# Pacing of the row gathers on the GpSimd queue in the common-case path

A Trainium2 kernel in raw Bass, reviewed for correctness before it was run.

## The reference

~~~python
import numpy as np
import jax
import jax.numpy as jnp
def _softmax(x, axis=-1):
    return jax.nn.softmax(x, axis=axis)
def _gelu(x):
    return jax.nn.gelu(x, approximate=True)
def _silu(x):
    return jax.nn.silu(x)
def _sigmoid(x):
    return jax.nn.sigmoid(x)
def _layernorm(x, axis=-1, eps=1e-05):
    m = jnp.mean(x, axis=axis, keepdims=True)
    v = jnp.var(x, axis=axis, keepdims=True)
    return (x - m) / jnp.sqrt(v + eps)
def _scatter_add(tgt, idx, src, axis=0):
    return tgt.at[idx].add(src)
def _segment_sum(src, seg, n):
    return jax.ops.segment_sum(src, seg, n)
kernel_name = 'mk_gnn_resnorm_d1_gnn_r32_1f46d2'
def setup_inputs(seed: int=0):
    np.random.seed(seed)
    _w = jnp.asarray
    def _rec_inputs():
        import jax
        import jax.numpy as jnp
        _gk = jax.random.key(seed)
        x = -0.0003713 + 1 * jax.random.normal(jax.random.fold_in(_gk, 1), (50000, 128), jnp.float32)
        _s = jax.random.randint(jax.random.fold_in(_gk, 2), (25000,), 0, 50000, jnp.int32)
        _d = jax.random.randint(jax.random.fold_in(_gk, 3), (25000,), 0, 50000, jnp.int32)
        _loop = jnp.arange(50000, dtype=jnp.int32)
        src = jnp.concatenate([_s, _d, _loop])
        dst = jnp.concatenate([_d, _s, _loop])
        _o = jnp.argsort(dst, stable=True)
        src = src[_o]
        dst = dst[_o]
        return (x, src, dst)
    x, src, dst = _rec_inputs()
    def _L0_gnn_setup():
        import jax, jax.numpy as jnp
        import numpy as np
        NUM_NODES = 3125
        NUM_EDGES = 50000
        IN_DIM = 128
        OUT_DIM = 128
        key = jax.random.key(seed)
        k_x, k_e, k_ws, k_bs, k_wn, k_bn = jax.random.split(key, 6)
        bound = 1.0 / np.sqrt(IN_DIM)
        return {'x': jax.random.normal(k_x, (NUM_NODES, IN_DIM), dtype=jnp.float32), 'W_self': jax.random.uniform(k_ws, (OUT_DIM, IN_DIM), jnp.float32, -bound, bound), 'b_self': jax.random.uniform(k_bs, (OUT_DIM,), jnp.float32, -bound, bound), 'W_neigh': jax.random.uniform(k_wn, (OUT_DIM, IN_DIM), jnp.float32, -bound, bound), 'b_neigh': jax.random.uniform(k_bn, (OUT_DIM,), jnp.float32, -bound, bound), 'edge_index': jax.random.randint(k_e, (2, NUM_EDGES), 0, NUM_NODES, dtype=jnp.int64)}
    _L0_gnn_all = _L0_gnn_setup()
    _L0_gnn_in = {k: v for k, v in _L0_gnn_all.items() if k in ('W_self', 'b_self', 'W_neigh', 'b_neigh')}
    del _L0_gnn_all
    return {'x': x, 'src': src, 'dst': dst, 'L0_gnn_W_self': _L0_gnn_in['W_self'], 'L0_gnn_b_self': _L0_gnn_in['b_self'], 'L0_gnn_W_neigh': _L0_gnn_in['W_neigh'], 'L0_gnn_b_neigh': _L0_gnn_in['b_neigh']}
def reference(x, src, dst, L0_gnn_W_self, L0_gnn_b_self, L0_gnn_W_neigh, L0_gnn_b_neigh):
    import jax
    import jax.numpy as jnp
    def _L0_gnn_ref(x, W_self, b_self, W_neigh, b_neigh, edge_index):
        import jax, jax.numpy as jnp
        import numpy as np
        NUM_NODES = 3125
        NUM_EDGES = 50000
        IN_DIM = 128
        OUT_DIM = 128
        h_self = x @ W_self.T + b_self
        src, dst = (edge_index[0], edge_index[1])
        messages = x[src] @ W_neigh.T + b_neigh
        h_neigh = jax.ops.segment_sum(messages, dst, num_segments=x.shape[0])
        return jax.nn.relu(h_self + h_neigh)
    edge_index = jnp.stack([src, dst])
    x = _layernorm(x + _L0_gnn_ref(x, L0_gnn_W_self, L0_gnn_b_self, L0_gnn_W_neigh, L0_gnn_b_neigh, edge_index), axis=-1)
    return x
_drawn_inputs = setup_inputs
def setup_inputs(seed=0):
    import zlib
    import numpy as np
    out = dict(_drawn_inputs(seed))
    spreads = {}
    factors = {}
    for name, (base, spread) in spreads.items():
        noise = np.random.default_rng([zlib.crc32(name.encode()), seed]).standard_normal(out[name].shape)
        drawn = base * np.exp(spread * noise) if base else spread * noise
        out[name] = jnp.asarray(drawn.astype(out[name].dtype))
    for name, factor in factors.items():
        out[name] = (out[name] * factor).astype(out[name].dtype)
    return out
~~~

## The kernel before

This version passed the check below.

Parts that the change does not touch are left out, as marked.

~~~python
import numpy as np
import concourse.bass as bass
from concourse import mybir
from contextlib import ExitStack
FP32 = mybir.dt.float32
BF16 = mybir.dt.bfloat16
INT32 = mybir.dt.int32
ALU = mybir.AluOpType
ACT = mybir.ActivationFunctionType
AXIS_X = mybir.AxisListType.X
P = 128
NODES, DIM, EDGES = 50000, 128, 100000
EPS = 1e-5
EDGE_ROWS = 125
EDGE_COLS = EDGES // EDGE_ROWS
BLOCK = 200
BLOCKS = EDGES // BLOCK
BLOCKS_PER_ROW = EDGE_COLS // BLOCK
TILES = -(-NODES // P)
LAST_ROWS = NODES - (TILES - 1) * P
PACKED = EDGES - NODES
CHUNKS = -(-PACKED // P)
COLUMNS = 4
SPREAD = 99
ENTRIES = SPREAD * COLUMNS
WINDOW = 312
SHIFT_BITS = 8
HIGH_BITS = -(1 << 16)
PAD = 400
NO_NODE = 65535
AT_ONCE = 2
TRIO = 3
TRIOS = -(-TILES // TRIO)
FIRST_TRIOS = SPREAD // TRIO
DEEP = 6
RAMP = 3
PARTS = 3
BIAS_ROWS = (TRIO + 1) * PARTS
SPAN = 192
PAIR = 2
LONGEST = WINDOW - P
LAP = 4096
MARGIN = SPAN
LAPS = -(-NODES // LAP)
DRIFT = 640
TIGHT_DRIFT = 384
END_DRIFT = 192
TIGHT_CHUNKS = 42
END_CHUNKS = 9
RING = 24
GATHER_SEMS = 8
SUM_BANKS = 4
LOAD = 8
GEN_EDGES = 125
GEN_STEPS = EDGES // GEN_EDGES
GEN_ROWS = 125
GEN_TILES = NODES // GEN_ROWS
ZERO_ROWS = 28
SUM_ROWS = 14 * P * ZERO_ROWS
def gnn_kernel(nc, x, src, dst, w_self, b_self, w_neigh, b_neigh, out):
    with ExitStack() as ctx:
        def sb(name, shape, dtype=FP32):
            return ctx.enter_context(nc.sbuf_tensor(name, shape, dtype))
        def sem(name):
            return ctx.enter_context(nc.semaphore(name))
        weights = build_constants(nc, sb, sem, w_self, b_self, w_neigh, b_neigh)
        with ExitStack() as fast:
            build_common_case(nc, fast, weights, x, src, dst, out)
        with ExitStack() as general:
            build_general_case(nc, general, weights, x, src, dst, out)
def drift_of(chunk):
    from_end = min(chunk, CHUNKS - chunk)
    return END_DRIFT if from_end <= END_CHUNKS else TIGHT_DRIFT if from_end <= TIGHT_CHUNKS else DRIFT
def chunks_starting_below(node):
    return 1 + max(c for c in range(CHUNKS) if P * c - drift_of(c) < node)
def whole_pairs(chunks):
    return min(CHUNKS, -(-chunks // PAIR) * PAIR)
def sums_needed(trio):
    return chunks_starting_below(P * TRIO * (trio + 1))
def sums_ahead(trio):
    return whole_pairs(sums_needed(min(trio + (trio >= RAMP), TRIOS - 1)) + PAIR)
def lap_joined_after(lap):
    return chunks_starting_below(lap * LAP)
def lap_read_by(lap):
    return min(TRIOS - 1, (lap * LAP + MARGIN - 1) // (P * TRIO))
def lap_reused_from(lap):
    return -(-((lap + 1) * LAP - DRIFT - SPAN + 1) // P)
class Constants:
    pass
def build_constants(nc, sb, sem, w_self, b_self, w_neigh, b_neigh):
    k = Constants()
    k.column = sb("column", [P, P])
    k.partition = sb("partition", [P, 1])
    k.identity = sb("identity", [P, P])
    k.ones = sb("ones", [P, 1])
    k.eps = sb("eps", [P, 1])
    k.ws = sb("ws", [P, DIM])
    k.wn = sb("wn", [P, DIM])
    k.wsum = sb("wsum", [P, DIM])
    k.ws_t = sb("ws_t", [P, DIM])
    k.wn_t = sb("wn_t", [P, DIM])
    k.wsum_t = sb("wsum_t", [P, DIM])
    k.bn = sb("bn", [P, DIM])
    k.bs_row = sb("bs_row", [1, DIM])
    k.bn_row = sb("bn_row", [1, DIM])
    k.bias_row = sb("bias_row", [1, 2, DIM])
    k.bias_rest = sb("bias_rest", [1, 2, 2, DIM])
    k.bias_part = sb("bias_part", [1, 3, 2, DIM], BF16)
    k.bias = sb("bias", [BIAS_ROWS, TRIO, DIM], BF16)
    k.row0 = sb("row0", [P, P])
    k.is_row0 = sb("is_row0", [P, 1])
    k.needs_general = sb("needs_general", [1, 1], INT32)
    return_sems(k, sem)
    k.inputs = (w_self, b_self, w_neigh, b_neigh)
    return k
def return_sems(k, sem):
    k.iotas = sem("iotas")
    k.weights_landed = sem("weights_landed")
    k.bn_landed = sem("bn_landed")
    k.consts_made = sem("consts_made")
    k.weights_turned = sem("weights_turned")
    k.weights_copied = sem("weights_copied")
    k.parts_made = sem("parts_made")
    k.parts_landed = sem("parts_landed")
def build_common_case(nc, ctx, k, x, src, dst, out):
    def sb(name, shape, dtype=FP32):
        return ctx.enter_context(nc.sbuf_tensor(name, shape, dtype))
    def sem(name):
        return ctx.enter_context(nc.semaphore(name))
    def scratch(name, shape, dtype):
        return nc.dram_tensor(name, shape, dtype, kind="Internal").ap()
    w_self, b_self, w_neigh, b_neigh = k.inputs
    src_padded = scratch("src_padded", (EDGES + PAD, 1), INT32)
    dst_padded = scratch("dst_padded", (EDGES + PAD, 1), INT32)
    degrees_dram = scratch("degrees_dram", (ENTRIES * PARTS, P), BF16)
    edge_src = sb("edge_src", [EDGE_ROWS, EDGE_COLS], INT32)
    edge_dst = sb("edge_dst", [EDGE_ROWS, EDGE_COLS + 1], INT32)
    flag_a = sb("flag_a", [EDGE_ROWS, EDGE_COLS])
    flag_b = sb("flag_b", [EDGE_ROWS, EDGE_COLS])
    pads = sb("pads", [1, 2, PAD], INT32)
    end_dst = sb("end_dst", [1, BLOCKS], INT32)
    end_at = sb("end_at", [1, BLOCKS])
    ends = sb("ends", [1, 2, BLOCKS])
    ones_row = sb("ones_row", [1, P])
    below = [sb(f"below{j}", [SPREAD, BLOCKS]) for j in range(COLUMNS)]
    dst_ahead = sb("dst_ahead", [SPREAD, COLUMNS, BLOCK])
    rank_bound = sb("rank_bound", [SPREAD, COLUMNS])
    limit = sb("limit", [SPREAD, COLUMNS])
    counts = sb("counts", [SPREAD, 2, COLUMNS])
    block = sb("block", [SPREAD, 2, COLUMNS])
    block_index = sb("block_index", [SPREAD, 2, COLUMNS], INT32)
    in_block = sb("in_block", [SPREAD, 2, COLUMNS])
    dst_block = sb("dst_block", [SPREAD, 2, COLUMNS, BLOCK], INT32)
    place = sb("place", [SPREAD, 2, COLUMNS])
    place_index = sb("place_index", [SPREAD, 2, COLUMNS], INT32)
    checks = sb("checks", [P, 4])
    check_sums = sb("check_sums", [1, 4])
    check_all = sb("check_all", [1, 1])
    src_window = sb("src_window", [SPREAD, COLUMNS, WINDOW], INT32)
    dst_window = sb("dst_window", [SPREAD, COLUMNS, WINDOW + 1], INT32)
    tile_dst = sb("tile_dst", [SPREAD, COLUMNS, WINDOW + 1], INT32)
    words = [sb(f"words{i}", [SPREAD, AT_ONCE, WINDOW], INT32) for i in range(2)]
    flag = sb("flag", [SPREAD, AT_ONCE, WINDOW])
    moves = sb("moves", [SPREAD, AT_ONCE, WINDOW], INT32)
    first_dst = sb("first_dst", [SPREAD, COLUMNS])
    pair_field = sb("pair_field", [SPREAD, 2, COLUMNS, P], INT32)
    pair_value = sb("pair_value", [SPREAD, 2, COLUMNS, P])
    chunk_src = sb("chunk_src", [P, ENTRIES], INT32)
    chunk_dst = sb("chunk_dst", [P, ENTRIES])
    first_node = sb("first_node", [P, ENTRIES])
    local = sb("local", [P, ENTRIES])
    carry = sb("carry", [P, ENTRIES])
    offset_all = sb("offset_all", [1, ENTRIES], INT32)
    offsets = sb("offsets", [1, ENTRIES + LOAD], INT32)
    raw_at = sb("raw_at", [SPREAD, WINDOW])
    kept_in_tile = sb("kept_in_tile", [SPREAD, COLUMNS])
    degrees = sb("degrees", [SPREAD, COLUMNS, P], BF16)
    expected = sb("expected", [1, CHUNKS])
    gap = sb("gap", [1, CHUNKS])
    faults = sb("faults", [1, 8])
    unused = sb("unused", [1, CHUNKS])
    columns = sb("columns", [P, SPAN + 2])
    ring = sb("ring", [P, RING, DIM])
    x_in = [sb(f"x_in{i}", [P, TRIO, DIM]) for i in range(DEEP)]
    pick = [sb(f"pick{i}", [P, TRIO, SPAN + 2]) for i in range(DEEP)]
    sums_t = sb("sums_t", [P, LAP + MARGIN])
    x_t = [sb(f"x_t{i}", [P, TRIO, P]) for i in range(2)]
    degrees_t = [sb(f"degrees_t{i}", [BIAS_ROWS, P], BF16) for i in range(DEEP)]
    y = [sb(f"y{i}", [P, TRIO, DIM]) for i in range(DEEP)]
    stats = [sb(f"stats{i}", [P, TRIO, 6]) for i in range(DEEP)]
    mean_var = [sb(f"mean_var{i}", [P, TRIO, 2]) for i in range(DEEP)]
    std = [sb(f"std{i}", [P, TRIO]) for i in range(DEEP)]
    rstd = [sb(f"rstd{i}", [P, TRIO]) for i in range(DEEP)]
    minus_mean = [sb(f"minus_mean{i}", [P, TRIO]) for i in range(DEEP)]
    result = [sb(f"result{i}", [P, TRIO, DIM]) for i in range(DEEP)]
    bank = [ctx.enter_context(nc.psum_tensor(f"bank{i}", [P, 512], FP32)) for i in range(8)]
    sum_bank, xt_bank, h_bank, list_bank = bank[0:4], bank[4], bank[5:7], bank[7]
    ends_bank = bank[0:2]
    edges_landed = sem("edges_landed")
    next_landed = sem("next_landed")
    next_set = sem("next_set")
    pads_set = sem("pads_set")
    padded_stored = sem("padded_stored")
    ends_landed = sem("ends_landed")
    ends_known = sem("ends_known")
    ends_spread = sem("ends_spread")
    blocks_found = sem("blocks_found")
    block_landed = [sem(f"block_landed{i}") for i in range(2 * COLUMNS)]
    places_found = sem("places_found")
    window_landed = [sem(f"window_landed{i}") for i in range(COLUMNS)]
    tile_window_landed = [sem(f"tile_window_landed{i}") for i in range(COLUMNS)]
    fields_done = sem("fields_done")
    fields_turned = sem("fields_turned")
    chunks_known = sem("chunks_known")
    firsts_spread = sem("firsts_spread")
    offsets_known = sem("offsets_known")
    locals_known = sem("locals_known")
    degrees_done = sem("degrees_done")
    degrees_stored = sem("degrees_stored")
    dve_order = sem("dve_order")
    checks_done = sem("checks_done")
    checks_summed = sem("checks_summed")
    gathered = [sem(f"gathered{i}") for i in range(GATHER_SEMS)]
    sums_cleared = sem("sums_cleared")
    x_landed = [sem(f"x_landed{i}") for i in range(DEEP)]
    degrees_landed = [sem(f"degrees_landed{i}") for i in range(DEEP)]
    pick_built = sem("pick_built")
    chunks_summed = sem("chunks_summed")
    sums_placed = sem("sums_placed")
    laps_joined = sem("laps_joined")
    laps_cleared = sem("laps_cleared")
    xt_turned = sem("xt_turned")
    xt_copied = sem("xt_copied")
    h_done = sem("h_done")
    y_done = sem("y_done")
    stats_done = sem("stats_done")
    mean_var_done = sem("mean_var_done")
    std_done = sem("std_done")
    rstd_done = sem("rstd_done")
    norm_ready = sem("norm_ready")
    result_done = sem("result_done")
    stored = [sem(f"stored{i}") for i in range(DEEP)]
    def tiles_of(tau):
        return (1, LAST_ROWS) if tau == TRIOS - 1 else (TRIO, P)
    def chunks_of(tau):
        return range(tau * TRIO, min(tau * TRIO + TRIO, CHUNKS))
    def rows_of(dram, tau):
        tiles, rows = tiles_of(tau)
        first = tau * TRIO * P
        return dram[first:first + (tiles - 1) * P + rows, :].rearrange("(t p) d -> p t d", t=tiles)
    def gathers_upto(tau):
        return 16 * (TRIO * (tau // GATHER_SEMS) + len(chunks_of(tau)))
    joined_at = {(lap * LAP) // (P * TRIO): lap for lap in range(1, LAPS)}
    cleared_at = {lap_read_by(lap): lap for lap in range(LAPS - 1)}
    with nc.Block() as block_:
        @block_.sync
        def _(sp):
            sp.dma_start(end_dst[:], dst.rearrange("(b e) -> b e", e=BLOCK)[:, BLOCK - 1:BLOCK].rearrange("b o -> o b"),
                         allow_slow_non_contiguous=True).then_inc(ends_landed, 16)
            for padded, edges in ((dst_padded, dst), (src_padded, src)):
                sp.dma_start(padded[0:EDGES, :].rearrange("(p e) o -> p (e o)", p=EDGE_ROWS),
                             edges.rearrange("(p e) -> p e", p=EDGE_ROWS)).then_inc(padded_stored, 16)
            sp.wait_ge(pads_set, 2)
            for a, padded in enumerate((src_padded, dst_padded)):
                sp.dma_start(padded[EDGES:EDGES + PAD, :].rearrange("e o -> o e"), pads[:, a, :]).then_inc(padded_stored, 16)
            sp.dma_start(k.ws[:], w_self).then_inc(k.weights_landed, 16)
            sp.dma_start(k.wn[:], w_neigh).then_inc(k.weights_landed, 16)
            sp.dma_start(k.bs_row[:], b_self.rearrange("(a d) -> a d", a=1)).then_inc(k.weights_landed, 16)
            sp.dma_start(k.bn_row[:], b_neigh.rearrange("(a d) -> a d", a=1)).then_inc(k.weights_landed, 16)
            sp.dma_start(k.bn[:], b_neigh.rearrange("(a d) -> a d", a=1).partition_broadcast(P)).then_inc(k.bn_landed, 16)
            def load_x(tau):
                if tau >= DEEP:
                    sp.wait_ge(y_done, tau - DEEP + 1)
                sp.dma_start(x_in[tau % DEEP][0:tiles_of(tau)[1], 0:tiles_of(tau)[0], :], rows_of(x, tau)).then_inc(x_landed[tau % DEEP], 16)
            def load_degrees(tau):
                tiles, _ = tiles_of(tau)
                if tau >= DEEP:
                    sp.wait_ge(h_done, tau - DEEP + 1)
                sp.dma_start(degrees_t[tau % DEEP][0:tiles * PARTS, :],
                             degrees_dram[tau * TRIO * PARTS:(tau * TRIO + tiles) * PARTS, :]).then_inc(degrees_landed[tau % DEEP], 16)
            def store_degrees(part, j0, j1):
                sp.wait_ge(degrees_done, part)
                for j in range(j0, j1):
                    sp.dma_start(degrees_dram[j * SPREAD * PARTS:(j + 1) * SPREAD * PARTS, :].rearrange("(p a) n -> p a n", a=PARTS),
                                 degrees[:, j, :].unsqueeze(1).to_broadcast([SPREAD, PARTS, P])).then_inc(degrees_stored, 16)
                sp.wait_ge(degrees_stored, 16 * j1)
            def load_edges():
                sp.dma_start(edge_src[:], src.rearrange("(p e) -> p e", p=EDGE_ROWS)).then_inc(edges_landed, 16)
                sp.dma_start(edge_dst[:, 0:EDGE_COLS], dst.rearrange("(p e) -> p e", p=EDGE_ROWS)).then_inc(edges_landed, 16)
                sp.wait_ge(next_set, 1)
                sp.dma_start(edge_dst[0:EDGE_ROWS - 1, EDGE_COLS:EDGE_COLS + 1],
                             dst.rearrange("(p e) -> p e", p=EDGE_ROWS)[1:EDGE_ROWS, 0:1],
                             allow_slow_non_contiguous=True).then_inc(next_landed, 16)
            def store(tau):
                tiles, rows = tiles_of(tau)
                sp.wait_ge(result_done, tau + 1)
                sp.dma_start(rows_of(out, tau), result[tau % DEEP][0:rows, 0:tiles, :]).then_inc(stored[tau % DEEP], 16)
            sp.wait_ge(k.parts_made, 3)
            sp.wait_ge(window_landed[0], 32)
            for q in range(TRIO):
                sp.dma_start(k.bias[q * PARTS:(q + 1) * PARTS, q, :], k.bias_part[:, :, 0, :]).then_inc(k.parts_landed, 16)
                sp.dma_start(k.bias[TRIO * PARTS:BIAS_ROWS, q, :], k.bias_part[:, :, 1, :]).then_inc(k.parts_landed, 16)
            for tau in range(DEEP):
                load_x(tau)
            store_degrees(1, 0, 1)
            for tau in range(DEEP):
                load_degrees(tau)
            for tau in range(DEEP, TRIOS + DEEP + 2):
                if tau == FIRST_TRIOS:
                    store_degrees(2, 1, 2)
                if tau == FIRST_TRIOS + DEEP:
                    load_edges()
                if tau == 2 * FIRST_TRIOS:
                    store_degrees(3, 2, COLUMNS)
                if tau < TRIOS:
                    load_x(tau)
                    load_degrees(tau)
                if tau >= DEEP + 2:
                    store(tau - DEEP - 2)
            for i in range(DEEP):
                sp.wait_ge(stored[i], 16 * len(range(i, TRIOS, DEEP)))
        @block_.gpsimd
        def _(pool):
            def iota(out_, pattern, multiplier, base=0):
                return nc.gpsimd.iota(out_, pattern, base=base, channel_multiplier=multiplier, allow_small_or_imprecise_dtypes=True)
            iota(end_at[:], [[BLOCK, BLOCKS]], 0, BLOCK - 1).then_inc(k.iotas, 1)
            iota(limit[:], [[P * SPREAD, COLUMNS]], P).then_inc(k.iotas, 1)
            iota(k.column[:], [[1, P]], 0).then_inc(k.iotas, 1)
            iota(k.partition[:], [[1, 1]], 1).then_inc(k.iotas, 1)
            iota(raw_at[:], [[1, WINDOW]], 0).then_inc(k.iotas, 1)
            iota(columns[:], [[1, SPAN + 2]], 0).then_inc(k.iotas, 1)
            iota(expected[:], [[P, CHUNKS]], 0).then_inc(k.iotas, 1)
            nc.gpsimd.memset(sums_t[:, 0:MARGIN], 0.0).then_inc(sums_cleared, 1)
            nc.gpsimd.memset(sums_t[:, LAP:LAP + MARGIN], 0.0).then_inc(sums_cleared, 1)
            def load_blocks(a, js):
                for j in js:
                    nc.gpsimd.indirect_dma_start(dst_block[:, a, j, :], None, dst.rearrange("(b e) -> b e", e=BLOCK),
                                                 bass.IndirectOffsetOnAxis(ap=block_index[:, a, j:j + 1], axis=0)
                                                 ).then_inc(block_landed[a * COLUMNS + j], 16)
            def load_windows(js):
                for j in js:
                    for mine, padded in ((dst_window, dst_padded), (src_window, src_padded)):
                        nc.gpsimd.indirect_dma_start(mine[:, j, :], None, padded,
                                                     bass.IndirectOffsetOnAxis(ap=place_index[:, 0, j:j + 1], axis=0)
                                                     ).then_inc(window_landed[j], 16)
            def load_tile_windows(js):
                for j in js:
                    nc.gpsimd.indirect_dma_start(tile_dst[:, j, :], None, dst_padded,
                                                 bass.IndirectOffsetOnAxis(ap=place_index[:, 1, j:j + 1], axis=0)
                                                 ).then_inc(tile_window_landed[j], 16)
            pool.wait_ge(blocks_found, 1)
            load_blocks(0, [0])
            pool.wait_ge(blocks_found, 2)
            load_blocks(0, range(1, COLUMNS))
            pool.wait_ge(blocks_found, 3)
            load_blocks(1, [0])
            pool.wait_ge(padded_stored, 64)
            pool.wait_ge(places_found, 1)
            load_windows([0])
            load_blocks(1, range(1, COLUMNS))
            pool.wait_ge(places_found, 2)
            load_windows(range(1, COLUMNS))
            pool.wait_ge(places_found, 3)
            load_tile_windows(range(COLUMNS))
            def gather(c):
                tau = c // TRIO
                if c % TRIO == 0 and tau >= GATHER_SEMS:
                    pool.wait_ge(gathered[tau % GATHER_SEMS], gathers_upto(tau - GATHER_SEMS))
                if c >= RING:
                    pool.wait_ge(chunks_summed, c - RING + 1)
                nc.gpsimd.indirect_dma_start(ring[:, c % RING, :], None, x,
                                             bass.IndirectOffsetOnAxis(ap=chunk_src[:, c:c + 1], axis=0)
                                             ).then_inc(gathered[tau % GATHER_SEMS], 16)
            pool.wait_ge(chunks_known, 1)
            for c in range(SPREAD):
                gather(c)
            pool.wait_ge(chunks_known, 3)
            for c in range(SPREAD, 2 * SPREAD):
                gather(c)
            pool.wait_ge(chunks_known, 5)
            for c in range(2 * SPREAD, CHUNKS):
                gather(c)
        @block_.vector
        def _(dve):
            chain = [0]
            def link(ins):
                chain[0] += 1
                ins.then_inc(dve_order, 1)
                dve.wait_ge(dve_order, chain[0])
            v = nc.vector
            v.memset(pads[:, 0, :], 0).then_inc(pads_set, 1)
            v.memset(pads[:, 1, :], NODES).then_inc(pads_set, 1)
            v.memset(edge_dst[:, EDGE_COLS:EDGE_COLS + 1], NO_NODE).then_inc(next_set, 1)
            v.memset(ones_row[:], 1.0)
            dve.wait_ge(k.iotas, 4)
            v.tensor_scalar(k.identity[:], k.column[:], k.partition[:, 0:1], None, ALU.is_equal).then_inc(k.consts_made, 1)
            link(v.tensor_scalar(k.is_row0[:], k.partition[:], 0.0, None, ALU.is_equal))
            v.tensor_scalar(k.row0[:], k.column[:], 0.0, k.is_row0[:, 0:1], ALU.mult, ALU.add)
            dve.wait_ge(ends_landed, 16)
            v.tensor_tensor(ends[:, 0, :], end_at[:], end_dst[:], ALU.subtract).then_inc(ends_known, 1)
            v.tensor_copy(ends[:, 1, :], end_dst[:]).then_inc(ends_known, 1)
            v.memset(k.ones[:], 1.0)
            v.memset(k.eps[:], EPS)
            v.memset(checks[:], 0.0)
            for i in range(DEEP):
                v.memset(degrees_t[i][:], 1.0)
            link(v.memset(k.bias[:], 0.0))
            def find_blocks(a, j0, j1):
                for j in range(j0, j1):
                    ins = v.tensor_scalar(below[j][:], ends_bank[a][0:SPREAD, 0:BLOCKS],
                                          limit[:, j:j + 1], 0.0, (ALU.is_le, ALU.is_lt)[a], ALU.add, accum_out=counts[:, a, j:j + 1])
                link(ins)
                link(v.tensor_scalar(block[:, a, j0:j1], counts[:, a, j0:j1], float(BLOCKS - 1), None, ALU.min))
                v.tensor_copy(block_index[:, a, j0:j1], block[:, a, j0:j1]).then_inc(blocks_found, 1)
            def find_rank_places(j0, j1):
                for j in range(j0, j1):
                    dve.wait_ge(block_landed[j], 16)
                v.tensor_tensor(dst_ahead[:, j0:j1, :], dst_block[:, 0, j0:j1, :],
                                raw_at[:, 0:BLOCK].unsqueeze(1).to_broadcast([SPREAD, j1 - j0, BLOCK]), ALU.subtract)
                link(v.scalar_tensor_tensor(rank_bound[:, j0:j1], block[:, 0, j0:j1], float(BLOCK), limit[:, j0:j1], ALU.mult, ALU.subtract))
                for j in range(j0, j1):
                    ins = v.tensor_scalar(below[j][:, 0:BLOCK], dst_ahead[:, j, :], rank_bound[:, j:j + 1], 0.0,
                                          ALU.is_ge, ALU.add, accum_out=in_block[:, 0, j:j + 1])
                link(ins)
                link(v.scalar_tensor_tensor(place[:, 0, j0:j1], block[:, 0, j0:j1], float(BLOCK), in_block[:, 0, j0:j1], ALU.mult, ALU.add))
                v.tensor_scalar(place_index[:, 0, j0:j1], place[:, 0, j0:j1], -1.0, None, ALU.add).then_inc(places_found, 1)
            def find_tile_places(j0, j1):
                for j in range(j0, j1):
                    dve.wait_ge(block_landed[COLUMNS + j], 16)
                    ins = v.tensor_scalar(below[j][:, 0:BLOCK], dst_block[:, 1, j, :], limit[:, j:j + 1], 0.0,
                                          ALU.is_lt, ALU.add, accum_out=in_block[:, 1, j:j + 1])
                link(ins)
                link(v.scalar_tensor_tensor(place[:, 1, j0:j1], block[:, 1, j0:j1], float(BLOCK), in_block[:, 1, j0:j1], ALU.mult, ALU.add))
                v.tensor_copy(place_index[:, 1, j0:j1], place[:, 1, j0:j1]).then_inc(places_found, 1)
            dve.wait_ge(k.iotas, 7)
            dve.wait_ge(ends_spread, 1)
            find_blocks(0, 0, 1)
            find_blocks(0, 1, COLUMNS)
            dve.wait_ge(ends_spread, 2)
            find_blocks(1, 0, COLUMNS)
            find_rank_places(0, 1)
            def pack_start(j0, j1):
                js, at = slice(j0, j1), slice(0, j1 - j0)
                for j in range(j0, j1):
                    dve.wait_ge(window_landed[j], 32)
                v.tensor_tensor(flag[:, at, :], dst_window[:, js, 1:WINDOW + 1], dst_window[:, js, 0:WINDOW], ALU.is_equal)
                link(v.tensor_copy(first_dst[:, js], dst_window[:, js, 0]))
                for j in range(j0, j1):
                    ins = v.scalar_tensor_tensor(moves[:, j - j0, :], dst_window[:, j, 0:WINDOW], first_dst[:, j:j + 1], flag[:, j - j0, :],
                                                 ALU.subtract, ALU.mult)
                link(ins)
                link(v.scalar_tensor_tensor(words[1][:, at, :], src_window[:, js, :], 16, moves[:, at, :],
                                            ALU.logical_shift_left, ALU.bitwise_or))
            def shift_select(j0, j1, bit):
                js = slice(0, j1 - j0)
                step = 1 << bit
                old, new = 1 - bit % 2, bit % 2
                put = min(WINDOW, P + (1 << SHIFT_BITS) - 2 * step)
                read = min(WINDOW, put + step)
                link(v.tensor_scalar(moves[:, js, 0:read], words[old][:, js, 0:read], 31 - bit, 31,
                                     ALU.logical_shift_left, ALU.arith_shift_right))
                link(v.scalar_tensor_tensor(words[new][:, js, 0:put], moves[:, js, 0:put], -1, words[old][:, js, 0:put],
                                            ALU.bitwise_xor, ALU.bitwise_and))
            def shift_move(j0, j1, bit):
                js = slice(0, j1 - j0)
                step = 1 << bit
                old, new = 1 - bit % 2, bit % 2
                put = min(WINDOW, P + (1 << SHIFT_BITS) - 2 * step)
                read = min(WINDOW, put + step)
                link(v.copy_predicated(words[new][:, js, 0:read - step], moves[:, js, step:read], words[old][:, js, step:read]))
            def pack_bits(j0, j1, bits):
                for bit in bits:
                    shift_select(j0, j1, bit)
                    shift_move(j0, j1, bit)
            def pack_end(j0, j1):
                js, at = slice(j0, j1), slice(0, j1 - j0)
                final = words[1 - SHIFT_BITS % 2]
                v.tensor_scalar(pair_field[:, 0, js, :], final[:, at, 0:P], 16, None, ALU.logical_shift_right)
                link(v.tensor_scalar(pair_field[:, 1, js, :], final[:, at, 0:P], 0xFFFF, None, ALU.bitwise_and))
                for j in range(j0, j1):
                    v.tensor_scalar(pair_value[:, 1, j, :], pair_field[:, 1, j, :], first_dst[:, j:j + 1], None, ALU.add)
                v.tensor_copy(pair_value[:, 0, js, :], pair_field[:, 0, js, :]).then_inc(fields_done, 1)
            def degrees_start(j0, j1):
                js, at = slice(j0, j1), slice(0, j1 - j0)
                for j in range(j0, j1):
                    dve.wait_ge(tile_window_landed[j], 16)
                v.tensor_tensor(flag[:, at, :], tile_dst[:, js, 1:WINDOW + 1], tile_dst[:, js, 0:WINDOW], ALU.not_equal)
                for j in range(j0, j1):
                    ins = v.scalar_tensor_tensor(moves[:, j - j0, :], tile_dst[:, j, 0:WINDOW], limit[:, j:j + 1], raw_at[:], ALU.subtract, ALU.subtract)
                link(ins)
                link(v.scalar_tensor_tensor(words[1][:, at, :], moves[:, at, :], -1.0, flag[:, at, :], ALU.mult, ALU.mult))
            def degrees_bits(j0, j1, bits):
                pack_bits(j0, j1, bits)
            def degrees_end(j0, j1):
                js = slice(j0, j1)
                at = slice(0, j1 - j0)
                final = words[1 - SHIFT_BITS % 2]
                v.reduce_max(kept_in_tile[:, js], final[:, at, 0:P], AXIS_X)
                v.tensor_copy(degrees[:, js, 0:1], final[:, at, 0:1])
                link(v.tensor_tensor(degrees[:, js, 1:P], final[:, at, 1:P], final[:, at, 0:P - 1], ALU.subtract))
                dve.sem_inc(degrees_done, 1)
            def spread_lists(part, c0, c1):
                r0, r1 = max(c0 - 1, 0), c1 - 1
                dve.wait_ge(firsts_spread, part)
                link(v.tensor_copy(first_node[:, c0:c1], list_bank[:, 0:c1 - c0]))
                v.tensor_copy(offset_all[:, c0:c1], first_node[0:1, c0:c1])
                v.tensor_tensor(carry[:, r0:r1], chunk_dst[:, r0:r1], first_node[:, r0 + 1:r1 + 1], ALU.is_equal)
                link(v.tensor_tensor(local[:, c0:c1], chunk_dst[:, c0:c1], first_node[:, c0:c1], ALU.subtract))
                link(v.scalar_tensor_tensor(local[:, r0:r1], carry[:, r0:r1], float(SPAN), local[:, r0:r1], ALU.mult, ALU.max))
                v.tensor_scalar(offsets[:, c0:c1], offset_all[:, c0:c1], LAP - 1, None, ALU.bitwise_and).then_inc(offsets_known, 1)
            dve.wait_ge(k.weights_landed, 64)
            v.tensor_tensor(k.wsum[:], k.ws[:], k.wn[:], ALU.add).then_inc(k.consts_made, 1)
            v.tensor_copy(k.bias_row[:, 0, :], k.bn_row[:])
            link(v.tensor_tensor(k.bias_row[:, 1, :], k.bs_row[:], k.bn_row[:], ALU.add))
            v.tensor_copy(k.bias_part[:, 0, :, :], k.bias_row[:]).then_inc(k.parts_made, 1)
            dve.wait_ge(k.parts_made, 1)
            link(v.tensor_tensor(k.bias_rest[:, 0, :, :], k.bias_row[:], k.bias_part[:, 0, :, :], ALU.subtract))
            v.tensor_copy(k.bias_part[:, 1, :, :], k.bias_rest[:, 0, :, :]).then_inc(k.parts_made, 1)
            dve.wait_ge(k.parts_made, 2)
            link(v.tensor_tensor(k.bias_rest[:, 1, :, :], k.bias_rest[:, 0, :, :], k.bias_part[:, 1, :, :], ALU.subtract))
            v.tensor_copy(k.bias_part[:, 2, :, :], k.bias_rest[:, 1, :, :]).then_inc(k.parts_made, 1)
# ... lines 522 to 838 left out
def build_general_case(nc, ctx, k, x, src, dst, out):
    ROW = DIM + 4
    def sb(name, shape, dtype=FP32):
        return ctx.enter_context(nc.sbuf_tensor(name, shape, dtype))
    def sem(name):
        return ctx.enter_context(nc.semaphore(name))
    sums_dram = nc.dram_tensor("sums_dram", (SUM_ROWS, ROW), FP32, kind="Internal").ap()
# ... lines 846 to 873 left out
    totals_bank = ctx.enter_context(nc.psum_tensor("totals_bank", [P, 512], FP32))
    turn_bank = ctx.enter_context(nc.psum_tensor("turn_bank", [P, 512], FP32))
    h_bank = ctx.enter_context(nc.psum_tensor("gen_h_bank", [P, 512], FP32))
# ... lines 877 to 898 left out
    EDGE_LINKS = 9
    TILE_LINKS = 5
# ... lines 901 to 908 left out
    with nc.Block() as block:
        @block.sync
        def _(sp):
# ... lines 912 to 930 left out
            only_if_needed(sp, program)
        @block.gpsimd
        def _(pool):
            def program(pool):
                pool.wait_ge(zeroed, 16 * (SUM_ROWS // (P * ZERO_ROWS)))
                with pool.Fori(0, GEN_STEPS, 1) as s:
                    pool.wait_ge(step_landed, s * 48 + 48)
                    pool.sem_inc(rows_wanted, 1)
                    nc.gpsimd.indirect_dma_start(rows[:, 0:DIM], None, x,
                                                 bass.IndirectOffsetOnAxis(ap=src_own[:, 0:1], axis=0)).then_inc(rows_landed, 16)
                    pool.wait_ge(target_done, s + 1)
                    pool.wait_ge(totals_copied, s + 1)
                    pool.sem_inc(adds_wanted, 1)
                    nc.gpsimd.indirect_dma_start(sums_dram, bass.IndirectOffsetOnAxis(ap=target[:, 0:1], axis=0), totals[:], None,
                                                 compute_op=ALU.add).then_inc(added, 16)
            only_if_needed(pool, program)
# ... lines 947 to 1027 left out
INPUTS = ["x", "src", "dst", "L0_gnn_W_self", "L0_gnn_b_self", "L0_gnn_W_neigh", "L0_gnn_b_neigh"]
def kernel(**inputs):
# ... lines 1030 to 1033 left out
    for name in INPUTS:
        a = np.ascontiguousarray(inputs[name])
        arrays[f"in_{name}"] = a
        args.append(nc.dram_tensor(f"in_{name}", a.shape, mybir.dt.from_np(a.dtype), kind="ExternalInput").ap())
    out = nc.dram_tensor("out", (NODES, DIM), FP32, kind="ExternalOutput").ap()
# ... lines 1039 to 1042 left out
~~~

## The change

The change spaces out the 391 indirect gathers that GpSimd issues to fill the ring of neighbour rows. Before each gather the Pool engine clears a small dummy tile, `spacer`, of 96 fp32 columns, so that descriptor generation is paced and the other DMA traffic gets a more even share. No result depends on the contents of `spacer`, and the gathers, their waits and their increments stay as they were.

~~~diff
--- before.py
+++ after.py
@@ -47,8 +47,9 @@
 END_DRIFT = 192
 TIGHT_CHUNKS = 42
 END_CHUNKS = 9
 RING = 24
+SPACING = 96
 GATHER_SEMS = 8
 SUM_BANKS = 4
 LOAD = 8
 GEN_EDGES = 125
@@ -180,8 +181,9 @@
     faults = sb("faults", [1, 8])
     unused = sb("unused", [1, CHUNKS])
     columns = sb("columns", [P, SPAN + 2])
     ring = sb("ring", [P, RING, DIM])
+    spacer = sb("spacer", [P, SPACING])
     x_in = [sb(f"x_in{i}", [P, TRIO, DIM]) for i in range(DEEP)]
     pick = [sb(f"pick{i}", [P, TRIO, SPAN + 2]) for i in range(DEEP)]
     sums_t = sb("sums_t", [P, LAP + MARGIN])
     x_t = [sb(f"x_t{i}", [P, TRIO, P]) for i in range(2)]
@@ -367,8 +369,9 @@
                 if c % TRIO == 0 and tau >= GATHER_SEMS:
                     pool.wait_ge(gathered[tau % GATHER_SEMS], gathers_upto(tau - GATHER_SEMS))
                 if c >= RING:
                     pool.wait_ge(chunks_summed, c - RING + 1)
+                nc.gpsimd.memset(spacer[:], 0.0)
                 nc.gpsimd.indirect_dma_start(ring[:, c % RING, :], None, x,
                                              bass.IndirectOffsetOnAxis(ap=chunk_src[:, c:c + 1], axis=0)
                                              ).then_inc(gathered[tau % GATHER_SEMS], 16)
             pool.wait_ge(chunks_known, 1)
~~~

## The check

The check is the build for the chip, then a run in the instruction-level simulator with its race detector on. The run must end, and the outputs must be finite and agree with the reference within bounds. The ways it can end:

A. it passes
B. a data race: two accesses to the same memory (SBUF, PSUM or DRAM) that nothing orders, a PSUM bank conflict among them
C. a semaphore race: a wait that different increments can meet, or an increment or clear that is not ordered with a wait and can change what the wait sees
D. deadlock or hang: instructions wait on each other for ever, whether the build finds the cycle, the simulator stops, or the run times out
E. NaN or inf turns up in an output or on the way
F. wrong values: finite, but they differ from the reference by more than the check allows
G. a read of memory that was never written or still holds another tile's data, or an access out of bounds
H. the build refuses the kernel: no space, an operand or instruction that the hardware rules do not allow, or a check of the builder such as low-precision accumulation
I. the chip stops the program with an error

## The review, before the run

**`spacer`, the only new memory.** `gather(c)` now runs `nc.gpsimd.memset(spacer[:], 0.0)` before every indirect DMA. The calls cover c = 0..98, 99..197 and 198..390, so there are 391 writes of the same 128 x 384 bytes. Nothing reads the tile, so neither stale data nor a NaN can come from it.

The open question is what orders write c+1 after write c. The memset has no `.then_inc`, so no semaphore ever records that it has finished before the next memset is issued.

The waits inside `gather` do not fill that gap:
- `pool.wait_ge(gathered[...], ...)` starts at trio 8, which is c = 24, and observes DMA completions.
- `pool.wait_ge(chunks_summed, c - RING + 1)` starts at c = 24 and observes the summing of ring slots.
- The waits on `chunks_known` stand only at c = 0, 99 and 198.

For c = 0..23 the queue holds memset, gather, memset, gather, with no wait at all after the first `chunks_known`. The memsets of c = 0 and c = 1 are therefore ordered only by their place in the Pool queue. A gather's own completion increment does not vouch for the memset issued before it.

**Is program order enough?** On silicon, probably yes here. The Trainium skill's GPSIMD Engine Reference says that consecutive Pool instructions are not a barrier between the Q7 cores, but each core takes its own 16 partitions in order, and both writes are zeros. A detector that demands a completion edge between same-engine accesses would still report a write-write race.

The unchanged code suggests that the check is that strict. `below = [sb(f"below{j}", [SPREAD, BLOCKS]) for j in range(COLUMNS)]` spends four tiles of 2,000 bytes on discarded outputs of accumulating instructions. In the code shown, nothing reads `below`. One tile would be enough if unlinked writes of the same bytes on one engine were accepted.

Other visible rewrites on the Vector engine, such as `moves`, `words` and `flag`, pass through `link(...)`, which increments `dve_order` and waits for it. On the Pool engine, the iotas and the two memsets of `sums_t` in this block write disjoint bytes. The passing version therefore shows no unlinked overwrite on this engine that would prove it is allowed.

**Ring and gather semaphores.** `ring[:, c % RING, :]` is still guarded by `chunks_summed`. `gathered[tau % GATHER_SEMS]` still gets 16 per gather, and `gathers_upto` is unchanged. The memset adds no increment, so no count shifts.

**Deadlock.** The memset waits for nothing and has no consumer. It only delays the gathers, and 391 short writes are little work. No new cycle arises.

**Space.** `spacer` takes 384 bytes per partition. The constants come to about 11.6 KB and the common-case tiles shown to about 171 KB, so roughly 183 KB are in use. That is below the roughly 208 KiB usable per partition. The general case allocates after the fast stack has closed.

**Operand rules.** This is an fp32 SBUF memset on 128 partitions, the same form as the existing clears of `sums_t`, and PSUM is not involved. A Pool write can share ports with the Vector engine, which affects time only.

**Values.** The tile is a separate allocation. The ring, `chunk_src` and all arithmetic are untouched, so finite but wrong results have no route.

**Least trusted place.** It is the repeated `nc.gpsimd.memset(spacer[:], 0.0)`, with one buffer and no completion edge. Incrementing a semaphore on each memset and waiting for it before the next would close the doubt. What remains uncertain is whether the detector accepts Pool program order for two writes of the same partitions.

A 33%, B 60%, C 1%, D 2%, E 0.5%, F 1%, G 0.5%, H 1.5%, I 0.5%.

Forecast: B.

## The result

The version failed with a data race.

~~~text
RaceCondition: Single-core race (core 0)
WRITE(spacer) without proper synchronization with prior op WRITE(spacer) which is Pool instruction #35, but this WRITE is only synchronized with Pool instructions through #12.
Prior Instruction I-944 :  PL Memset wait:S[chunks_known]>=1 out=[dt.float32@spacer_set:[[96, 128], [1, 96]]] mode=Const constant=0 
Current Instruction I-948 :  PL Memset out=[dt.float32@spacer_set:[[96, 128], [1, 96]]] mode=Const constant=0 
~~~

## The repair

A later version passed the same check. Against the failing version:

~~~diff
--- before.py
+++ after.py
@@ -42,19 +42,18 @@
 LAP = 4096
 MARGIN = SPAN
 LAPS = -(-NODES // LAP)
 DRIFT = 640
 TIGHT_DRIFT = 384
 END_DRIFT = 192
 TIGHT_CHUNKS = 42
 END_CHUNKS = 9
 RING = 24
-SPACING = 96
 GATHER_SEMS = 8
 SUM_BANKS = 4
 LOAD = 8
 GEN_EDGES = 125
 GEN_STEPS = EDGES // GEN_EDGES
 GEN_ROWS = 125
 GEN_TILES = NODES // GEN_ROWS
 ZERO_ROWS = 28
 SUM_ROWS = 14 * P * ZERO_ROWS
@@ -176,19 +175,19 @@
     raw_at = sb("raw_at", [SPREAD, WINDOW])
     kept_in_tile = sb("kept_in_tile", [SPREAD, COLUMNS])
     degrees = sb("degrees", [SPREAD, COLUMNS, P], BF16)
     expected = sb("expected", [1, CHUNKS])
     gap = sb("gap", [1, CHUNKS])
     faults = sb("faults", [1, 8])
     unused = sb("unused", [1, CHUNKS])
     columns = sb("columns", [P, SPAN + 2])
     ring = sb("ring", [P, RING, DIM])
-    spacer = sb("spacer", [P, SPACING])
+    spacer = sb("spacer", [P, CHUNKS])
     x_in = [sb(f"x_in{i}", [P, TRIO, DIM]) for i in range(DEEP)]
     pick = [sb(f"pick{i}", [P, TRIO, SPAN + 2]) for i in range(DEEP)]
     sums_t = sb("sums_t", [P, LAP + MARGIN])
     x_t = [sb(f"x_t{i}", [P, TRIO, P]) for i in range(2)]
     degrees_t = [sb(f"degrees_t{i}", [BIAS_ROWS, P], BF16) for i in range(DEEP)]
     y = [sb(f"y{i}", [P, TRIO, DIM]) for i in range(DEEP)]
     stats = [sb(f"stats{i}", [P, TRIO, 6]) for i in range(DEEP)]
     mean_var = [sb(f"mean_var{i}", [P, TRIO, 2]) for i in range(DEEP)]
     std = [sb(f"std{i}", [P, TRIO]) for i in range(DEEP)]
@@ -364,19 +363,19 @@
             load_windows(range(1, COLUMNS))
             pool.wait_ge(places_found, 3)
             load_tile_windows(range(COLUMNS))
             def gather(c):
                 tau = c // TRIO
                 if c % TRIO == 0 and tau >= GATHER_SEMS:
                     pool.wait_ge(gathered[tau % GATHER_SEMS], gathers_upto(tau - GATHER_SEMS))
                 if c >= RING:
                     pool.wait_ge(chunks_summed, c - RING + 1)
-                nc.gpsimd.memset(spacer[:], 0.0)
+                nc.gpsimd.memset(spacer[:, c:c + 1], 0.0)
                 nc.gpsimd.indirect_dma_start(ring[:, c % RING, :], None, x,
                                              bass.IndirectOffsetOnAxis(ap=chunk_src[:, c:c + 1], axis=0)
                                              ).then_inc(gathered[tau % GATHER_SEMS], 16)
             pool.wait_ge(chunks_known, 1)
             for c in range(SPREAD):
                 gather(c)
             pool.wait_ge(chunks_known, 3)
             for c in range(SPREAD, 2 * SPREAD):
                 gather(c)
~~~

## Which parts matter

Each of these was run through the same check:

- only the part of the repair at lines 185 to 185 (from `spacer = sb("spacer", [P, SPACING])`) of the failing version: failed with a data race, as before
- only the part of the repair at lines 373 to 373 (from `nc.gpsimd.memset(spacer[:], 0.0)`) of the failing version: was refused by the build ("IndexError: slice (Some(96), Some(97), None) for dimension 1 is out of range [0, 96] for [128, 96] /   line 69, in gnn_kernel: build_common_case(nc, fast, weights, x, src, dst, out) /   line 324, in build_common_case: @block_.gpsimd")
- the repair without its part at lines 51 to 51 (from `SPACING = 96`) of the failing version: passed the check
- the repair without its part at lines 373 to 373 (from `nc.gpsimd.memset(spacer[:], 0.0)`) of the failing version: failed with a data race, as before

## Why

**The lines.** `gather(c)` calls `nc.gpsimd.memset(spacer[:], 0.0)` on every trip, and `spacer` is one tile of 128 x 96 fp32. Each call writes all of it. The memset carries no `.then_inc`, and nothing else in `gather` waits for it to finish.

**The order of events.** The code calls `pool.wait_ge(chunks_known, 1)` and then `gather(0)`. The report prints that wait on I-944, `PL Memset wait:S[chunks_known]>=1`, so I-944 is the memset of c = 0.

The waits inside `gather` need `tau >= GATHER_SEMS` (8, so c = 24) or `c >= RING` (24). The next `chunks_known` wait stands before c = 99. The memsets of c = 1 to 23 therefore follow with no wait at all.

I-948 is a memset of the same bytes printed with no wait. As the next memset in code order, that of c = 1 fits it. The tool says that this write is "only synchronized with Pool instructions through #12", while the earlier write is #35. Program order on the Pool queue did not count as synchronization.

**What the repair does.** The memset becomes `spacer[:, c:c + 1]` and the tile becomes `[P, CHUNKS]`. CHUNKS is 391 (50,000 edges packed by 128, rounded up), and the three loops cover c = 0 to 390. Every trip now writes its own column once, and nothing reads any of them.

No semaphore was added: the memsets are as unordered as before, but no two touch the same bytes. That is a cure, since the conflict itself is gone.

**What the runs of parts decide.**
- The wider tile alone still fails with the race, because the memset still covers the whole tile on every trip.
- The column slice alone is refused by the build, because column 96 lies outside a tile of 96 columns.
- The repair without the slice races again.
- The repair that keeps `SPACING = 96` passes, so dropping that constant is only tidying.

The slice removes the race, and the width makes the slice legal.

**What the evidence does not settle.** Each memset now writes one column instead of 96. No run shows whether it still spaces the gathers, or whether the longer one did.

The report names one pair. It does not show whether the waits from c = 24 on would have ordered the later memsets. An increment on each memset with a wait before the next one should also order the writes and keep the 96 columns; that is not run.

## On a chip

Probably no harm on a chip: the Trainium skill's GPSIMD Engine Reference says that each Q7 core serves its own 16 partitions and starts the next Pool instruction as soon as its share of the last is done, and here both writes are zeros that nothing reads. This is inferred from that page and the code, and no chip run is shown. The same pattern would matter if a Pool instruction read partitions that another core had just written.

## The review in hindsight

The review was right, and named the line and the pair of writes. The deciding step was to look for something that records the memset's completion before the next memset and to find none: "The memset has no `.then_inc`, so no semaphore ever records that it has finished." It then placed the trips with no wait at c = 0..23, which is where the reported pair lies.

It also drew on the unchanged code, where scratch tiles are kept apart in `below` and rewrites of `moves` and `words` go through `link(...)` (that of `flag` is followed by a linked instruction), to judge that program order would not be accepted.

One statement went further than the reported pair bears out. "A gather's own completion increment does not vouch for the memset issued before it" was put as fact, but the reported memset comes before any gather wait. The reported pair leaves that sentence untested, and the forecast did not need it.

## What to carry to other kernels

A dummy tile that nothing reads is still memory to the race detector. When an instruction added for pacing sits in a loop, ask what orders its write on one trip with its write on the next; the same engine and queue were not enough here. Either give each trip its own bytes, sized by the full trip count, or wait on the previous write's completion (the second was not run here). If disjoint slices make the instruction smaller, check again that it still serves its purpose.
